# A change to a kernel

A Trainium2 kernel in raw Bass. Each change is traced through the code before it is run; then its result is given, and at the end why.

## The inputs

From the reference program:

~~~python
kernel_name = 'mk_adaln_d1_jaxref_r8_ff96c9'
~~~

The reference program's inputs, by name, type and shape:

~~~text
L0_attn_x: float32 [16, 256, 128]
L0_attn_w_q: float32 [128, 128]
L0_attn_w_k: float32 [128, 128]
L0_attn_w_v: float32 [128, 128]
L0_attn_w_o: float32 [128, 128]
L0_ffn_k0: bool [256, 512]
L0_ffn_k1: bool [512, 512]
L0_ffn_k2: bool [512, 128]
L0_ffn_s0: float32 []
L0_ffn_s1: float32 []
L0_ffn_s2: float32 []
L0_c: float32 [16, 128]
L0_wmod: float32 [128, 768]
~~~

## The kernel

This version passes the check below. Parts that the changes do not touch are left out, as marked.

~~~python
import concourse.bass as bass
from concourse import mybir
from contextlib import ExitStack
import numpy as np
BATCHES, SEQ, EMB, HEADS = 16, 256, 128, 16
HEAD_DIM = EMB // HEADS
HIDDEN = 512
LANES = 128
TILES = SEQ // LANES
PARTS = 3
PRODUCTS = [(0, 0), (0, 1), (0, 2), (1, 0), (1, 1), (2, 0)]
SHARED = (4, 5)
# ... lines 13 to 17 left out
QUADS = HEADS // QUAD
# ... lines 19 to 21 left out
QUAD_AT = TILES * QUAD * BLOCK
# ... lines 23 to 25 left out
GROUP = 4
GROUPS = BATCHES * TILES // GROUP
BLOCKS = HIDDEN // LANES
STEPS = HEADS // 2
LEAD = 4
# ... lines 31 to 39 stand in the diff
        self.slot, self.pair = k % RING, k % 2
        self.known = k if isinstance(turn, int) else None
    def plus(self, d):
        return Batch(self.turn, self.k + d)
    def exists(self):
        return self.known is None or 0 <= self.known < BATCHES
    def number(self):
        return self.turn * RING + self.k
    def count(self, each, extra):
        return self.turn * (RING * each) + (self.k * each + extra)
    def in_slot(self, each):
        return self.turn * each + (self.k // RING + 1) * each
    def early(self):
        return self.known is not None and self.known < PROLOGUE
def wait(engine, sem, value):
    if not isinstance(value, int) or value > 0:
        engine.wait_ge(sem, value)
def adaln_block(nc: bass.Bass, x, wq, wk, wv, wo, rope, eye, pick, c_t, wmod, k0, k1, k2, scales, gate_rows, out):
# ... lines 58 to 62 left out
    with ctx:
        def sb(name, shape, dt=f32):
            return ctx.enter_context(nc.sbuf_tensor(name, shape, dt))
        def ps(name, shape):
            return ctx.enter_context(nc.psum_tensor(name, shape, f32))
        def sem(name):
            return ctx.enter_context(nc.semaphore(name))
        X = sb("X", [LANES, BATCHES, TILES, EMB])
# ... lines 71 to 80 left out
        MOD = sb("MOD", [EMB, 6, BATCHES])
        PICK = sb("PICK", [LANES, 2, LANES])
        GATE = sb("GATE", [EMB, 4, 2, BATCHES])
        SCALE = sb("SCALE", [LANES, 3])
        SIGN = sb("SIGN", [LANES, 2])
        SIGN2 = sb("SIGN2", [LANES, 2, 2])
        SIZE = sb("SIZE", [LANES, 5])
# ... lines 88 to 103 left out
        VS = [sb(f"VS{r}", [LANES, QUADS * V_STEP]) for r in range(RING)]
# ... lines 105 to 118 left out
        U0 = sb("U0", [EMB, 2, HIDDEN], u8)
        U1 = sb("U1", [LANES, BLOCKS, HIDDEN], u8)
        U2 = sb("U2", [LANES, BLOCKS, EMB], u8)
        W0 = sb("W0", [EMB, HIDDEN], f32r)
        W1 = sb("W1", [LANES, BLOCKS, HIDDEN], f32r)
        W2 = sb("W2", [LANES, BLOCKS, EMB], f32r)
        FBN = sb("FBN", [LANES, GROUP, 6])
        FMV = sb("FMV", [LANES, GROUP, 2])
# ... lines 127 to 133 stand in the diff
        LO = [sb(f"LO{n}", [LANES, BLOCKS, GROUP * LANES], f32r) for n in range(2)]
        FY = sb("FY", [EMB, 2, SEQ])
        OUT = sb("OUT", [LANES, GROUP, EMB])
        S1 = [ps(f"S1{n}", [LANES, 2, TILES, SEQ]) for n in range(2)]
        S2 = [ps(f"S2{n}", [LANES, TILES, SEQ]) for n in range(2)]
        OT = ps("OT", [LANES, 2, SEQ])
        P = ps("P", [LANES, 2 * SEQ])
        MT_PSUM = P[:, 0:SEQ // 2].bitcast(bf16)
        S1_BANKS = [S1[n][:, a, :, :].rearrange("p t k -> p (t k)") for n in range(2) for a in range(2)]
        S2_BANKS = [S2[n][:, :, :].rearrange("p t k -> p (t k)") for n in range(2)]
# ... lines 144 to 146 left out
        x_loaded = [sem(f"x_loaded{n}") for n in range(5)]
        eye_loaded, wqk_loaded, wv_loaded, wo_loaded = sem("eye_loaded"), sem("wqk_loaded"), sem("wv_loaded"), sem("wo_loaded")
        pick_loaded = sem("pick_loaded")
        gates_loaded, rope_loaded = sem("gates_loaded"), sem("rope_loaded")
        mod_loaded = sem("mod_loaded")
        ffn_loaded = sem("ffn_loaded")
        npart_set = sem("npart_set")
        ones_set, eyeb_set, one_set = sem("ones_set"), sem("eyeb_set"), sem("one_set")
        row_ones_set = [sem(f"row_ones_set{n}") for n in range(RING)]
        c_exp, silu_step, mod_ready, mod_step = sem("c_exp"), sem("silu_step"), sem("mod_ready"), sem("mod_step")
        mod_copied = sem("mod_copied")
        bn_ready, stats_ready, rstd_ready, var_ready, ln_step = sem("bn_ready"), sem("stats_ready"), sem("rstd_ready"), sem("var_ready"), sem("ln_step")
        xhat_ready, xT_ready, hT_ready = sem("xhat_ready"), sem("xT_ready"), sem("hT_ready")
        swapped = sem("swapped")
        q_ready, k_ready, v_ready, v_copied = sem("q_ready"), sem("k_ready"), sem("v_ready"), sem("v_copied")
        turned_q, turned_k, sum_ready = sem("turned_q"), sem("turned_k"), sem("sum_ready")
        part1, rest_ready, part2, part3 = sem("part1"), sem("rest_ready"), sem("part2"), sem("part3")
        stack_ready = [sem(f"stack_ready{n}") for n in range(RING)]
        mrows_ready = [sem(f"mrows_ready{n}") for n in range(RING)]
        norow_set = sem("norow_set")
        s1_ready, max_ready, mpart_step, mparts_ready = sem("s1_ready"), sem("max_ready"), sem("mpart_step"), sem("mparts_ready")
        mT_ready, mT_copied = sem("mT_ready"), sem("mT_copied")
        s2_ready, exp_ready, pv_ready, ot_copied = sem("s2_ready"), sem("exp_ready"), sem("pv_ready"), sem("ot_copied")
        y_turned, rden_ready, y_normed = sem("y_turned"), sem("rden_ready"), sem("y_normed")
        yT_ready, yT_copied, o_ready, x1_ready = sem("yT_ready"), sem("yT_copied"), sem("o_ready"), sem("x1_ready")
# ... lines 172 to 181 stand in the diff
        def stacked(b):
            first = 16 * STACK_DMAS
            return b.in_slot(first + 16) - 16
        X_CHUNKS = [0, 1, 2, 4, 8, 16]
        def projection_bank(b, which):
            return START[which] if b.early() else P
        def value_columns(r, first, last):
            blocks = VS[r][:, :].rearrange("p (q n) -> p q n", q=QUADS)[:, :, 0:QUAD_AT]
            return blocks.rearrange("p q (n x) -> p q n x", x=BLOCK)[:, :, :, first:last]
        def value_block(r, quad, t, c):
# ... lines 192 to 198 stand in the diff
            if layer == 0 and not (isinstance(g, int) and g == 0):
                f = (4, 0, 1, 2)[f]
            return FBANKS[f]
        block = ctx.enter_context(nc.Block())
        @block.sync
        def _(sp):
            def load_x(n):
                sp.dma_start(X[:, X_CHUNKS[n]:X_CHUNKS[n + 1]], x_v[:, X_CHUNKS[n]:X_CHUNKS[n + 1]]).then_inc(x_loaded[n], 16)
# ... lines 207 to 215 left out
            sp.dma_start(WMOD[:, 2 * EMB:6 * EMB], wmod[:, 2 * EMB:6 * EMB]).then_inc(gates_loaded, 16)
            sp.dma_start(SCALE[:, :], scales.to_broadcast([LANES, 3])).then_inc(gates_loaded, 16)
# ... lines 218 to 222 left out
            sp.dma_start(U0[:, :, :], k0.rearrange("(s p) n -> p s n", s=2)).then_inc(ffn_loaded, 16)
            sp.dma_start(U1[:, :, :], k1.rearrange("(s p) n -> p s n", s=BLOCKS)).then_inc(ffn_loaded, 16)
            sp.dma_start(U2[:, :, :], k2.rearrange("(s p) n -> p s n", s=BLOCKS)).then_inc(ffn_loaded, 16)
# ... lines 226 to 252 left out
            def iteration(b):
                prep, following = b.plus(3), b.plus(1)
                if prep.exists():
                    if b.known is None or prep.known >= RING:
                        clear_max_rows(prep)
                    swap(prep)
                if b.known == 0:
                    load_gates()
                if following.exists():
                    max_rows(following)
                if prep.exists():
                    whole_stack(prep)
# ... lines 265 to 279 left out
        def _(pool):
# ... lines 281 to 294 left out
            def normalise(b):
# ... lines 296 to 299 left out
                xs = X[:, b.known, :, :] if b.known is not None else X[:, bass.ds(b.number(), 1), :, :].rearrange("p o t e -> p (o t) e")
# ... lines 301 to 312 left out
            def rotate_and_split(b):
# ... lines 314 to 323 left out
                pool.tensor_tensor(REST[:, :, :], QK[:, :, :], QKP[b.pair][:, :, 0, :], ALU.subtract).then_inc(rest_ready, 1)
                wait(pool, rest_ready, b.count(1, 1))
                wait(pool, part2, b.count(1, 1))
                pool.tensor_tensor(QKP[b.pair][:, :, 2, :], REST[:, :, :], QKP[b.pair][:, :, 1, :],
                                   ALU.subtract).then_inc(part3, 1)
# ... lines 329 to 334 left out
            def second_part(b):
                pool.tensor_tensor(QKP[b.pair][:, :, 1, :], QK[:, :, :], QKP[b.pair][:, :, 0, :],
                                   ALU.subtract).then_inc(part2, 1)
            def split_max(b):
                wait(pool, max_ready, b.count(STEPS, STEPS))
# ... lines 340 to 344 left out
                pool.tensor_tensor(part[:, :, :, 0, :], nm, NZERO[:, :, :, :], ALU.add).then_inc(mpart_step, 1)
                wait(pool, mpart_step, b.count(3, 1))
                pool.tensor_tensor(NREST[:, :, :, :], nm, part[:, :, :, 0, :], ALU.subtract).then_inc(mpart_step, 1)
                wait(pool, mpart_step, b.count(3, 2))
                pool.tensor_tensor(part[:, :, :, 1, :], NREST[:, :, :, :], NZERO[:, :, :, :], ALU.add).then_inc(mpart_step, 1)
                wait(pool, mpart_step, b.count(3, 3))
                pool.tensor_tensor(part[:, :, :, 2, :], NREST[:, :, :, :], part[:, :, :, 1, :],
                                   ALU.subtract).then_inc(mparts_ready, 1)
            def gate_weights(b):
                wait(pool, o_ready, b.count(1, 0))
                ga = GA[:, b.known, :] if b.known is not None else GA[:, bass.ds(b.number(), 1), :].rearrange("p o e -> p (o e)")
                pool.tensor_tensor(WOG[:, :], WO[:, :], ga, ALU.mult).then_inc(wog_ready, 1)
            def iteration(b):
                tail, following, prep, ahead = b.plus(-1), b.plus(1), b.plus(3), b.plus(4)
                if tail.exists():
# ... lines 360 to 369 stand in the diff
                pool.wait_ge(f_stats, g + 1)
                if not isinstance(g, int) or g > 0:
                    pool.wait_ge(f_xhat, g)
                pool.tensor_tensor(FLN[:, 0, :], FMV[:, :, 1], CONST[:, 1, :], ALU.add).then_inc(f_ln_step, 1)
                pool.wait_ge(f_ln_step, g * 3 + 1)
                pool.tensor_tensor(FLN[:, 1, :], FLN[:, 0, :], CONST[:, 0, :], ALU.pow).then_inc(f_ln_step, 1)
                pool.wait_ge(f_ln_step, g * 3 + 2)
                pool.tensor_tensor(FLN[:, 2, :], FMV[:, :, 0], FLN[:, 1, :], ALU.mult).then_inc(f_ln_step, 1)
                pool.wait_ge(f_ln_step, g * 3 + 3)
                pool.tensor_tensor(FLN[:, 3, :], FLN[:, 2, :], CONST[:, 2, :], ALU.mult).then_inc(f_ln, 1)
            def h_low(g):
# ... lines 381 to 386 stand in the diff
            deviation(Batch(0, 0))
            pool.memset(NPART[:, :, :], 0.0).then_inc(npart_set, 1)
            pool.memset(NZERO[:, :, :, :], 0.0).then_inc(npart_set, 1)
            deviation(Batch(0, 1))
# ... lines 391 to 403 left out
            iteration(Batch(0, 0))
            pool.wait_ge(wo_loaded, 16)
            pool.wait_ge(ga_loaded, 16)
# ... lines 407 to 425 stand in the diff
        @block.scalar
        def _(act):
            act.wait_ge(mod_loaded, 32)
# ... lines 429 to 432 left out
            def modulate(b):
                wait(act, xT_ready, b.count(1, 1))
                if b.known == 0:
                    act.wait_ge(mod_step, 2)
                act.activation(HT[:, :], P[:, 0:SEQ], ACT.Identity, bias=col(MOD, 0, b),
                               scale=col(MOD, 1, b)).then_inc(hT_ready, 1)
# ... lines 439 to 442 left out
            def copy_gates():
                act.wait_ge(gates_turned, 1)
                act.activation(GROWS[:, :], P[0:BATCHES, 0:EMB], ACT.Copy).then_inc(grows_copied, 1)
                act.wait_ge(grows_copied, 1)
                act.dma_start(gate_rows, GROWS[:, :]).then_inc(grows_stored, 16)
            def copy_v(b):
# ... lines 449 to 458 left out
            def copy_ot(b):
# ... lines 460 to 462 left out
            def copy_yt(b):
                wait(act, yT_ready, b.count(1, 1))
                wait(act, o_ready, b.count(1, 0))
                act.activation(YT[:, :], P[:, 0:SEQ], ACT.Copy).then_inc(yT_copied, 1)
            def copy_mt(b):
# ... lines 468 to 472 left out
            def iteration(b):
                tail, following, prep, ahead = b.plus(-1), b.plus(1), b.plus(3), b.plus(4)
                for s in range(STEPS):
                    exps(b, 2 * s)
                    exps(b, 2 * s + 1)
                    if tail.exists():
                        if s == ACT_AT["copy_ot"]:
                            copy_ot(tail)
                        if s == ACT_AT["copy_yt"]:
                            copy_yt(tail)
                    elif s == ACT_AT["copy_yt"]:
                        copy_gates()
                    if prep.exists() and s == ACT_AT["copy_v"]:
                        copy_v(prep)
                    if following.exists() and s == ACT_AT["copy_mt"]:
# ... lines 488 to 495 stand in the diff
                    act.wait_ge(f_hlo, g)
                for u in range(2):
                    n = g * 2 + u
                    c = slice(n, n + 1) if isinstance(g, int) else bass.ds(n, 1)
                    ins = act.activation(FH[:, u, :], turned_bank(g)[:, u * SEQ:(u + 1) * SEQ], ACT.Identity,
                                         bias=MOD[:, 3, c], scale=MOD[:, 4, c])
                ins.then_inc(f_hT, 1)
            def f_relu(g, layer, kb):
                act.wait_ge(block_ready, g * 8 + (4 * layer + kb + 1))
                act.activation(HI[layer][:, kb, :], layer_bank(g, layer, kb), ACT.Relu).then_inc(hi_ready, 1)
# ... lines 506 to 551 left out
            copy_mt(Batch(0, 0))
            iteration(Batch(0, 0))
            with act.Fori(0, 2) as turn:
                for j in range(RING):
                    iteration(Batch(turn, 1 + j))
            for b in range(9, BATCHES):
# ... lines 558 to 570 stand in the diff
                f_group(g, True)
            f_group(GROUPS - 1, False)
        @block.vector
        def _(dve):
            def at(b):
                return b.known if b.known is not None else bass.ds(b.number(), 1)
            def statistics(b):
# ... lines 578 to 580 left out
                for t in range(TILES):
                    dve.bn_stats(BN[:, t, :], X[:, at(b), t, :]).then_inc(bn_ready, 1)
# ... lines 583 to 597 left out
            def modulation_first():
                dve.wait_ge(mod_ready, 1)
                dve.tensor_copy(MOD[:, 0, :], MOD_PSUM[:, 0:BATCHES]).then_inc(mod_step, 1)
                dve.tensor_scalar(MOD[:, 1, :], MOD_PSUM[:, BATCHES:2 * BATCHES], 1.0, None, ALU.add).then_inc(mod_step, 1)
            def gates():
                dve.wait_ge(mod_copied, 1)
                dve.tensor_scalar(GATE[:, 0], MOD[:, 2:6:3, :], -1.0, None, ALU.mult)
                dve.tensor_scalar(GATE[:, 1], MOD[:, 2:6:3, :], 0.0, 2.0, ALU.is_ge, ALU.mult).then_inc(mod_step, 1)
                dve.wait_ge(mod_step, 3)
                dve.tensor_tensor(GATE[:, 2], MOD[:, 2:6:3, :], GATE[:, 0], ALU.max).then_inc(mod_step, 1)
                dve.wait_ge(mod_step, 4)
                dve.tensor_scalar(GATE[:, 3], GATE[:, 2], 0.25, None, ALU.max)
# ... lines 610 to 631 stand in the diff
                wait(dve, sum_ready, b.count(1, 0))
                dve.tensor_tensor(TURNED[:, 0, :], projection_bank(b, "q"), ROPE[:, 0, :], ALU.mult).then_inc(turned_q, 1)
            def turn_k(b):
                wait(dve, k_ready, b.count(1, 1))
                dve.tensor_tensor(TURNED[:, 1, :], projection_bank(b, "k"), ROPE[:, 1, :], ALU.mult).then_inc(turned_k, 1)
            def turn_qk(b):
# ... lines 638 to 641 left out
                dve.tensor_tensor(TURNED[:, :, :].rearrange("p a (r t) -> p a r t", r=2), qk,
                                  ROPE[:, :, :].rearrange("p a (r t) -> p a r t", r=2), ALU.mult).then_inc(turned_k, 1)
            def maxima(b, j):
# ... lines 645 to 647 left out
                dve.tensor_reduce(NMAX[:, b.pair, :, :, j].rearrange("p t a -> p a t"), S1[j % 2][:, :, :, :], AX.X, ALU.max,
                                  negate=True).then_inc(max_ready, 1)
            def normalise_y(b):
# ... lines 651 to 655 left out
                dve.tensor_tensor(YN[:, :, :].rearrange("p t (h d) -> p (t h) d", d=HEAD_DIM), y[:, :, 0:HEAD_DIM],
                                  RDEN[:, :, :].rearrange("p t h -> p (t h)").unsqueeze(2).to_broadcast(
                                      [LANES, TILES * HEADS, HEAD_DIM]), ALU.mult).then_inc(y_normed, 1)
            def add_attention(b):
                wait(dve, o_ready, b.count(1, 1))
                xs = X[:, at(b), :, :] if b.known is not None else X[:, at(b), :, :].rearrange("p o t e -> p (o t) e")
                dve.tensor_tensor(xs, P[:, 0:SEQ].rearrange("p (t e) -> p t e", t=TILES), xs,
                                  ALU.add).then_inc(x1_ready, 1)
            def iteration(b):
                tail, prep, ahead = b.plus(-1), b.plus(3), b.plus(5)
                for s in range(STEPS):
                    m = b.plus(1 + (s + LEAD) // STEPS)
                    if ahead.exists() and s == DVE_AT["statistics"] + 1:
                        ready_to_aggregate(ahead)
                    if m.exists():
                        maxima(m, (s + LEAD) % STEPS)
                    if prep.exists() and s == DVE_AT["turn"]:
                        turn_qk(prep)
                    if ahead.exists() and s == DVE_AT["statistics"]:
                        statistics(ahead)
                    if tail.exists():
                        if s == DVE_AT["y"]:
                            normalise_y(tail)
                        if s == DVE_AT["add"]:
                            add_attention(tail)
                    if ahead.exists() and s == DVE_AT["statistics"] + 1:
# ... lines 682 to 712 stand in the diff
            def f_statistics(g):
                if not isinstance(g, int) or g > 0:
                    dve.wait_ge(f_ln, g)
                for t in range(GROUP):
                    ins = dve.bn_stats(FBN[:, t, :], XF[:, tile_at(g, t), :])
                ins.then_inc(f_bn, 1)
            def f_aggregate(g):
                for t in range(GROUP):
                    ins = dve.bn_aggr(FMV[:, t, :], FBN[:, t, :])
                ins.then_inc(f_stats, 1)
            def f_normalise(g):
                dve.wait_ge(f_ln, g + 1)
                if not isinstance(g, int) or g > 0:
                    dve.wait_ge(f_xT, g)
                for t in range(GROUP):
                    ins = dve.tensor_scalar(FXH[:, t:t + 1, :], XF[:, tile_at(g, t), :], FLN[:, 1, t:t + 1],
                                            FLN[:, 3, t:t + 1], ALU.mult, ALU.add)
                ins.then_inc(f_xhat, 1)
# ... lines 731 to 747 stand in the diff
                dve.wait_ge(y_back, g + 1)
                if not isinstance(g, int) or g > 0:
                    dve.wait_ge(out_stored, g * 16)
                dve.tensor_tensor(OUT[:, :, :], OT[:, :, :].rearrange("p a (t e) -> p (a t) e", e=EMB),
                                  XF[:, tile_at(g, 0, GROUP), :], ALU.add).then_inc(out_ready, 1)
            def f_group(g, ahead):
# ... lines 754 to 760 left out
                if ahead > 1:
                    f_statistics(g + 2)
                    dve.wait_ge(f_bn, g + 3)
# ... lines 764 to 770 left out
            def sum_parts(b):
                wait(dve, turned_k, b.count(1, 1))
                wait(dve, part2, b.count(1, 0))
                dve.tensor_tensor(QK[:, :, :], TURNED[:, :, 0:SEQ], TURNED[:, :, SEQ:2 * SEQ],
                                  ALU.add).then_inc(sum_ready, 1)
            def rest_part(b):
# ... lines 777 to 779 left out
                dve.tensor_tensor(REST[:, :, :], QK[:, :, :], QKP[b.pair][:, :, 0, :], ALU.subtract).then_inc(rest_ready, 1)
            def third_part(b):
                wait(dve, rest_ready, b.count(1, 1))
                wait(dve, part2, b.count(1, 1))
                dve.tensor_tensor(QKP[b.pair][:, :, 2, :], REST[:, :, :], QKP[b.pair][:, :, 1, :],
                                  ALU.subtract).then_inc(part3, 1)
# ... lines 786 to 789 left out
            first, second, third, fourth = (Batch(0, n) for n in range(4))
# ... lines 791 to 796 left out
            dve.tensor_tensor(SILU[:, 0, :], SILU[:, 2, :], CT[:, :], ALU.mult).then_inc(silu_step, 1)
# ... lines 798 to 826 left out
            iteration(Batch(0, 0))
            with dve.Fori(0, 2) as turn:
                for j in range(RING):
                    iteration(Batch(turn, 1 + j))
# ... lines 831 to 850 stand in the diff
            f_group(GROUPS - 2, 1)
            f_group(GROUPS - 1, 0)
            f_output(GROUPS - 1)
        @block.tensor
        def _(pe):
# ... lines 856 to 861 left out
            def turn_x(b):
# ... lines 863 to 867 left out
                else:
                    wait(pe, x1_ready, b.count(1, -4))
# ... lines 870 to 884 left out
            def project_v(b):
# ... lines 886 to 889 left out
                else:
                    wait(pe, yT_copied, b.count(1, -PROLOGUE))
# ... lines 892 to 897 left out
            def scores_for_max(b, j, a):
# ... lines 899 to 901 left out
                if a == 1:
                    wait(pe, max_ready, b.count(STEPS, j - 1))
# ... lines 904 to 918 left out
            def turn_max(b):
                wait(pe, mparts_ready, b.count(1, 1))
                if b.known == 0:
                    pe.wait_ge(hT_ready, PROLOGUE + 1)
                    pe.wait_ge(eyeb_set, 1)
                elif b.plus(2).exists():
# ... lines 925 to 930 stand in the diff
                ins.then_inc(mT_ready, 1)
            def weigh_values(b, quad):
                wait(pe, exp_ready, b.count(HEADS, QUAD * quad + QUAD))
# ... lines 934 to 948 left out
            def turn_y(b):
                wait(pe, ot_copied, b.count(1, 1))
                if b.plus(4).exists():
# ... lines 952 to 957 stand in the diff
                        ins = pe.transpose(P[:, at:at + LANES], OTS[:, part, t * LANES:(t + 1) * LANES], PICK[:, part, :])
                ins.then_inc(y_turned, 1)
            def turn_y_back(b):
                wait(pe, y_normed, b.count(1, 1))
                for t in range(TILES):
                    ins = pe.transpose(P[:, t * LANES:(t + 1) * LANES], YN[:, t, :], EYE[:, :])
                ins.then_inc(yT_ready, 1)
            def project_out(b):
                wait(pe, wog_ready, b.count(1, 1))
                wait(pe, yT_copied, b.count(1, 1))
# ... lines 968 to 973 left out
            def turn_gates():
                pe.wait_ge(turned_k, PROLOGUE + 1)
                pe.wait_ge(mod_step, 6)
                pe.transpose(P[0:BATCHES, 0:EMB], MOD[:, 2, :], EYE[:, :]).then_inc(gates_turned, 1)
            def iteration(b):
                tail, following, prep, ahead = b.plus(-1), b.plus(1), b.plus(3), b.plus(4)
                for s in range(STEPS):
                    m, j = b.plus(1 + (s + LEAD) // STEPS), (s + LEAD) % STEPS
                    shifted_scores(b, 2 * s)
                    if m.exists():
                        scores_for_max(m, j, 1)
                    shifted_scores(b, 2 * s + 1)
                    if m.exists():
                        scores_for_max(m, j, 0)
                    if prep.exists() and s == PE_AT["qk"]:
                        project_qk(prep)
                    if tail.exists():
                        if s == PE_AT["last_values"]:
                            weigh_values(tail, 3)
                        if s == PE_AT["turn_y"]:
                            turn_y(tail)
                    elif s == PE_AT["gates"]:
                        turn_gates()
                    if s in PE_AT["values"]:
                        weigh_values(b, PE_AT["values"].index(s))
                    if tail.exists():
                        if s == PE_AT["turn_y_back"]:
                            turn_y_back(tail)
                        if s == PE_AT["out"]:
                            project_out(tail)
                    if prep.exists() and s == PE_AT["v"]:
                        project_v(prep)
                    if following.exists() and s == PE_AT["turn_max"]:
# ... lines 1007 to 1021 stand in the diff
                    pe.wait_ge(f_hT, g)
                for t in range(GROUP):
                    ins = pe.transpose(turned_bank(g)[:, t * LANES:(t + 1) * LANES], FXH[:, t, :], EYE[:, :])
# ... lines 1025 to 1030 stand in the diff
                    if f > 0 and not (isinstance(g, int) and g == 0):
                        pe.wait_ge(lo_ready, g * 8 + (f - 4))
# ... lines 1033 to 1048 stand in the diff
                for kb in range(BLOCKS):
                    pe.wait_ge(lo_ready, g * 8 + (kb + 5))
                    pe.matmul(P[:, :], W2[:, kb, :], HI[1][:, kb, :], start=(kb == 0), stop=False)
                    ins = pe.matmul(P[:, :], W2[:, kb, :], LO[1][:, kb, :], start=False, stop=(kb == BLOCKS - 1))
# ... lines 1053 to 1072 left out
            for n in range(PROLOGUE):
# ... lines 1074 to 1085 left out
                if n == 1:
                    pe.wait_ge(gates_loaded, 32)
# ... lines 1088 to 1103 left out
            with pe.Fori(0, 2) as turn:
                for j in range(RING):
                    iteration(Batch(turn, 1 + j))
            for b in range(9, BATCHES):
# ... lines 1108 to 1123 stand in the diff
                f_group(g, True)
            f_group(GROUPS - 1, False)
            f_turn_back(GROUPS - 1)
def rope_table():
# ... lines 1128 to 1145 left out
        pick.append(np.eye(LANES, dtype=np.float32)[:, order])
# ... lines 1147 to 1180 left out
~~~

## The check

Each version is built for the chip and then run in the instruction-level simulator with its race detector on. The run must end, and the outputs must be finite and agree with the reference within bounds. A version can fail by a data race, a semaphore race, a deadlock, NaN or inf, wrong values, a read of memory that it has not written, or a refusal by the build. The simulator fills memory that was never written with NaN and refuses most reads of bytes that still belong to an earlier tile. The race detector takes semaphore waits and drains, with what follows from them, as order. Queue order serves between TensorE's matmuls and transposes, except in the row-tile case below; on another engine it does not order a compute instruction's write after an earlier compute instruction's read, whatever the distance. It also counts as data races, when nothing orders them, two engines on one PSUM bank and 32-partition quadrant, reads included; two matmuls from different row tiles of one tiling mode into one bank and quadrant; and two Pool instructions in which different Q7 cores both read or both write the same 16 partitions, the cores being counted from each operand's start partition. A wait on an engine's compute instruction covers its earlier compute instructions. Most reads of SBUF or PSUM bytes last written under another tensor's name are refused, padding included.

## Change 1, to the kernel above

~~~diff
--- before.py
+++ after.py
@@ -31,9 +31,16 @@
 PROLOGUE = 3
 FIRST_X = 4
 PE_AT = dict(qk=0, values=(3, 5, 7), last_values=1, turn_y=2, turn_y_back=3, v=4, turn_max=5, out=6, turn_x=7, gates=3)
-ACT_AT = dict(copy_ot=1, copy_yt=3, copy_v=4, copy_mt=5, modulate=7, f_mod=7)
+ACT_AT = dict(copy_ot=1, copy_yt=3, copy_v=4, copy_mt=5, modulate=7)
 DVE_AT = dict(turn=0, statistics=5, y=2, add=6)
-FIRST_AT = dict(blocks=(4, 4, 5, 6))
+LAST = BATCHES - 1
+SIGNS, WIDE, NARROW = 9, 10, 11
+STATISTICS_AT = {0: (LAST - 4, 5), 1: (LAST - 3, 5), 2: (LAST, 3)}
+TURN_AT = {0: (LAST - 2, 4), 1: (LAST, 0)}
+HIGH_AT = {0: (LAST - 2, 5), 1: (LAST, 1)}
+LAYER0_STEP = 4
+LAYER1_AT = {0: ((0, 0, 4),), 2: ((1, 0, 2),), 4: ((1, 2, 4), (2, 0, 2)), 6: ((2, 2, 4),)}
+SPLIT1_AT = {1: 0, 5: 1, 7: 2}
 class Batch:
     def __init__(self, turn, k):
         self.turn, self.k = turn, k
@@ -127,7 +134,7 @@
         FLN = sb("FLN", [LANES, 4, GROUP])
         FXH = sb("FXH", [LANES, GROUP, EMB])
         FH = sb("FH", [EMB, 2, SEQ])
-        WDIFF = sb("WDIFF", [EMB, HIDDEN])
+        WDIFF = sb("WDIFF", [EMB, 2, HIDDEN])
         FHHI = sb("FHHI", [EMB, 2 * SEQ], f32r)
         FHLO = sb("FHLO", [EMB, 2 * SEQ], f32r)
         HI = [sb(f"HI{n}", [LANES, BLOCKS, GROUP * LANES], f32r) for n in range(2)]
@@ -172,10 +179,11 @@
         gates_turned, grows_copied, wog_ready = sem("gates_turned"), sem("grows_copied"), sem("wog_ready")
         grows_stored, ga_loaded = sem("grows_stored"), sem("ga_loaded")
         fw_ready = sem("fw_ready")
+        f_scaled = sem("f_scaled")
         f_bn, f_stats, f_ln_step, f_ln = sem("f_bn"), sem("f_stats"), sem("f_ln_step"), sem("f_ln")
         f_xhat, f_xT, f_hT, f_hhi, f_hlo = sem("f_xhat"), sem("f_xT"), sem("f_hT"), sem("f_hhi"), sem("f_hlo")
         sign_step, wdiff_ready = sem("sign_step"), sem("wdiff_ready")
-        block_ready, hi_ready, lo_ready = sem("block_ready"), sem("hi_ready"), sem("lo_ready")
+        block_ready, hi_first, hi_ready, lo_ready = sem("block_ready"), sem("hi_first"), sem("hi_ready"), sem("lo_ready")
         y_ready, y_gated, y_back, out_ready, out_stored = (sem("y_ready"), sem("y_gated"), sem("y_back"),
                                                            sem("out_ready"), sem("out_stored"))
         STACK_DMAS = len(PRODUCTS)
@@ -192,7 +200,7 @@
             at = QUAD_AT * quad + BLOCK * (QUAD * t + c) + (USED * quad if quad == PACKED else 0)
             return VS[r][:, at:at + BLOCK]
         def turned_bank(g):
-            return S1_BANKS[3] if isinstance(g, int) and g == 0 else S2_BANKS[1]
+            return P if isinstance(g, int) and g in TURN_AT else S2_BANKS[1]
         def x_chunk(b):
             return max(n for n in range(5) if X_CHUNKS[n] <= b)
         def layer_bank(g, layer, f):
@@ -360,10 +368,25 @@
                     gate_weights(tail)
                 if ahead.exists():
                     normalise(ahead)
-                if b.known == BATCHES - 2:
+                if b.known == SIGNS:
+                    signs()
+                if b.known == WIDE:
+                    wide_weights()
+                if b.known == NARROW:
+                    narrow_weights()
+                if b.known == LAST - 3:
                     f_norm(0)
+                if b.known == LAST - 2:
+                    f_normalise(0)
+                if b.known == LAST - 1:
+                    f_normalise(1)
                 if following.exists():
                     split_max(following)
+                if b.known == LAST - 2:
+                    f_norm(1)
+                    h_low(0)
+                if b.known == LAST:
+                    h_low(1)
                 if prep.exists():
                     rotate_and_split(prep)
             def f_norm(g):
@@ -381,6 +404,41 @@
                 pool.wait_ge(f_hhi, g + 1)
                 pool.tensor_tensor(FHLO[:, :], FH[:, :, :].rearrange("p a t -> p (a t)"),
                                    FHHI[:, :].bitcast(f32), ALU.subtract).then_inc(f_hlo, 1)
+            def f_normalise(g):
+                pool.wait_ge(f_ln, g + 1)
+                if g > 0:
+                    pool.wait_ge(f_xT, g)
+                xs = X[:, :, :, :].rearrange("p b t e -> p (b t) e")[:, g * GROUP:(g + 1) * GROUP, :]
+                column = [FLN[:, n, :].unsqueeze(2).to_broadcast([LANES, GROUP, EMB]) for n in range(4)]
+                pool.tensor_tensor(FXH[:, :, :], xs, column[1], ALU.mult).then_inc(f_scaled, 1)
+                pool.wait_ge(f_scaled, g + 1)
+                pool.tensor_tensor(FXH[:, :, :], FXH[:, :, :], column[3], ALU.add).then_inc(f_xhat, 1)
+            def signs():
+                pool.wait_ge(gates_loaded, 32)
+                pool.wait_ge(mod_step, 6)
+                pool.tensor_scalar(MOD[:, 4, :], MOD[:, 4, :], 1.0, None, ALU.add)
+                pool.tensor_scalar(SIGN[:, :], SCALE[:, 0:2], 0.0, 2.0, ALU.is_ge, ALU.mult).then_inc(sign_step, 1)
+                pool.wait_ge(sign_step, 1)
+                pool.tensor_scalar(SIGN[:, :], SIGN[:, :], -1.0, None, ALU.add).then_inc(sign_step, 1)
+                pool.wait_ge(sign_step, 2)
+                pool.tensor_tensor(SIZE[:, 0:2], SCALE[:, 0:2], SIGN[:, :], ALU.mult)
+                pool.tensor_scalar(SIGN2[:, 0, :], SIGN[:, :], 2.0, None, ALU.mult)
+                pool.tensor_scalar(SIGN2[:, 1, :], SIGN[:, :], -1.0, None, ALU.mult).then_inc(sign_step, 1)
+                pool.wait_ge(sign_step, 3)
+                pool.tensor_scalar(SIZE[:, 2:3], SIZE[:, 0:1], SIZE[:, 1:2], 8.0, ALU.mult, ALU.mult).then_inc(sign_step, 1)
+                pool.wait_ge(sign_step, 4)
+                pool.tensor_tensor(SIZE[:, 3:4], SIZE[:, 2:3], SCALE[:, 2:3], ALU.mult).then_inc(sign_step, 1)
+                pool.wait_ge(sign_step, 5)
+                pool.tensor_scalar(MOD[:, 5, :], MOD[:, 5, :], SIZE[:, 3:4], None, ALU.mult).then_inc(mod_step, 1)
+            def wide_weights():
+                pool.wait_ge(ffn_loaded, 48)
+                pool.tensor_scalar(W1[:, :, :], U1[:, :, :], SIGN2[:, 0, 1:2], SIGN2[:, 1, 1:2],
+                                   ALU.mult, ALU.add).then_inc(fw_ready, 1)
+                pool.tensor_scalar(W2[:, :, :], U2[:, :, :], 2.0, -1.0, ALU.mult, ALU.add).then_inc(fw_ready, 1)
+            def narrow_weights():
+                pool.tensor_scalar(WDIFF[:, :, :], U0[:, :, :], SIGN[:, 0:1], None, ALU.mult).then_inc(wdiff_ready, 1)
+                pool.wait_ge(wdiff_ready, 1)
+                pool.tensor_tensor(W0[:, :], WDIFF[:, 0, :], WDIFF[:, 1, :], ALU.subtract).then_inc(fw_ready, 1)
             pool.memset(ST[0][:, :, 0, :].bitcast(f32), 0.0)
             pool.memset(ST[0][:, :, 1, :].bitcast(f32), TWO_BF16_ONES).then_inc(row_ones_set[0], 1)
             pool.wait_ge(row_ones_set[0], 1)
@@ -407,19 +465,9 @@
             with pool.Fori(0, 2) as turn:
                 for j in range(RING):
                     iteration(Batch(turn, 1 + j))
-            for b in range(9, 14):
+            for b in range(9, BATCHES):
                 iteration(Batch(0, b))
-            pool.wait_ge(ffn_loaded, 48)
-            pool.wait_ge(sign_step, 5)
-            pool.tensor_scalar(W1[:, :, :], U1[:, :, :], SIGN2[:, 0, 1:2], SIGN2[:, 1, 1:2],
-                               ALU.mult, ALU.add).then_inc(fw_ready, 1)
-            pool.tensor_scalar(W2[:, :, :], U2[:, :, :], 2.0, -1.0, ALU.mult, ALU.add).then_inc(fw_ready, 1)
-            iteration(Batch(0, 14))
-            h_low(0)
-            iteration(Batch(0, 15))
-            f_norm(1)
-            gate_weights(Batch(0, 15))
-            h_low(1)
+            gate_weights(Batch(0, LAST))
             with pool.Fori(2, GROUPS) as g:
                 f_norm(g)
                 h_low(g)
@@ -488,8 +536,9 @@
                         copy_mt(following)
                     if ahead.exists() and s == ACT_AT["modulate"]:
                         modulate(ahead)
-                    if b.known == BATCHES - 2 and s == ACT_AT["f_mod"]:
-                        f_mod(0)
+                    for g in TURN_AT:
+                        if (b.known, s) == TURN_AT[g]:
+                            f_mod(g)
             def f_mod(g):
                 act.wait_ge(f_xT, g + 1)
                 if not isinstance(g, int) or g > 0:
@@ -558,13 +607,9 @@
                 iteration(Batch(0, b))
             last = Batch(0, BATCHES - 1)
             copy_ot(last)
-            f_mod(1)
-            f_relu(0, 1, 0)
+            f_relu(1, 0, 0)
             copy_yt(last)
-            f_relu(0, 1, 1)
-            f_relu(0, 1, 2)
-            f_relu(0, 1, 3)
-            for kb in range(BLOCKS):
+            for kb in range(1, BLOCKS):
                 f_relu(1, 0, kb)
             f_gate(0)
             with act.Fori(1, GROUPS - 1) as g:
@@ -610,22 +655,6 @@
                 dve.tensor_scalar(GATE[:, 0], GATE[:, 1], -1.0, None, ALU.add).then_inc(mod_step, 1)
                 dve.wait_ge(mod_step, 5)
                 dve.tensor_tensor(MOD[:, 2:6:3, :], GATE[:, 0], GATE[:, 3], ALU.mult).then_inc(mod_step, 1)
-            def signs():
-                dve.tensor_scalar(MOD[:, 4, :], MOD[:, 4, :], 1.0, None, ALU.add)
-                dve.tensor_scalar(SIGN[:, :], SCALE[:, 0:2], 0.0, 2.0, ALU.is_ge, ALU.mult).then_inc(sign_step, 1)
-                dve.wait_ge(sign_step, 1)
-                dve.tensor_scalar(SIGN[:, :], SIGN[:, :], -1.0, None, ALU.add).then_inc(sign_step, 1)
-                dve.wait_ge(sign_step, 2)
-                dve.tensor_tensor(SIZE[:, 0:2], SCALE[:, 0:2], SIGN[:, :], ALU.mult)
-                dve.tensor_scalar(SIGN2[:, 0, :], SIGN[:, :], 2.0, None, ALU.mult)
-                dve.tensor_scalar(SIGN2[:, 1, :], SIGN[:, :], -1.0, None, ALU.mult).then_inc(sign_step, 1)
-                dve.wait_ge(sign_step, 3)
-                dve.tensor_scalar(SIZE[:, 2:3], SIZE[:, 0:1], SIZE[:, 1:2], 8.0, ALU.mult, ALU.mult).then_inc(sign_step, 1)
-                dve.wait_ge(sign_step, 4)
-                dve.tensor_tensor(SIZE[:, 3:4], SIZE[:, 2:3], SCALE[:, 2:3], ALU.mult).then_inc(sign_step, 1)
-                dve.wait_ge(sign_step, 5)
-                dve.wait_ge(mod_step, 6)
-                dve.tensor_scalar(MOD[:, 5, :], MOD[:, 5, :], SIZE[:, 3:4], None, ALU.mult).then_inc(mod_step, 1)
             def turn_q(b):
                 wait(dve, q_ready, b.count(1, 1))
                 wait(dve, part1, b.count(1, 0))
@@ -682,31 +711,22 @@
                         aggregate(ahead)
                     if b.known == 0 and s == 1:
                         gates()
-                    if b.known == BATCHES - 3 and s == 0:
-                        signs()
-                    if b.known == BATCHES - 3 and s == 4:
-                        weights()
-                    if b.known == BATCHES - 2:
-                        if s == 0:
-                            dve.wait_ge(x1_ready, 4)
-                            f_statistics(0)
-                        if s == 1:
-                            dve.wait_ge(f_bn, 1)
-                            f_aggregate(0)
-                        if s == 4:
-                            f_normalise(0)
-                        if s == 5:
-                            f_statistics(1)
-                        if s == 7:
-                            dve.wait_ge(f_bn, 2)
-                            f_aggregate(1)
-                    if b.known == BATCHES - 1:
-                        if s == 0:
-                            h_high(0)
-                        for f in range(BLOCKS):
-                            if s == FIRST_AT["blocks"][f]:
-                                high(0, 0, f)
-                                low(0, 0, f)
+                    for g, (batch, step) in STATISTICS_AT.items():
+                        if (b.known, s) == (batch, step):
+                            dve.wait_ge(x1_ready, 2 * (g + 1))
+                            f_statistics(g)
+                        if (b.known, s) == (batch, step + 1):
+                            dve.wait_ge(f_bn, g + 1)
+                            f_aggregate(g)
+                    if b.known == LAST - 1 and s >= LAYER0_STEP:
+                        high(0, 0, s - LAYER0_STEP)
+                        low(0, 0, s - LAYER0_STEP)
+                    if b.known == LAST and s in SPLIT1_AT:
+                        high(0, 1, SPLIT1_AT[s])
+                        low(0, 1, SPLIT1_AT[s])
+                    for g in HIGH_AT:
+                        if (b.known, s) == HIGH_AT[g]:
+                            h_high(g)
             def tile_at(g, t, n=1):
                 return slice(g * GROUP + t, g * GROUP + t + n) if isinstance(g, int) else bass.ds(g * GROUP + t, n)
             XF = X[:, :, :, :].rearrange("p b t e -> p (b t) e")
@@ -731,17 +751,14 @@
             def h_high(g):
                 dve.wait_ge(f_hT, g + 1)
                 dve.tensor_copy(FHHI[:, :], FH[:, :, :].rearrange("p a t -> p (a t)")).then_inc(f_hhi, 1)
-            def weights():
-                dve.wait_ge(ffn_loaded, 48)
-                dve.wait_ge(sign_step, 5)
-                dve.tensor_tensor(WDIFF[:, :], U0[:, 0, :], U0[:, 1, :], ALU.subtract).then_inc(wdiff_ready, 1)
-                dve.wait_ge(wdiff_ready, 1)
-                dve.tensor_scalar(W0[:, :], WDIFF[:, :], SIGN[:, 0:1], None, ALU.mult).then_inc(fw_ready, 1)
             def high(g, layer, kb):
                 dve.wait_ge(block_ready, g * 8 + (4 * layer + kb + 1))
-                dve.tensor_scalar(HI[layer][:, kb, :], layer_bank(g, layer, kb), 0.0, None, ALU.max).then_inc(hi_ready, 1)
+                dve.tensor_scalar(HI[layer][:, kb, :], layer_bank(g, layer, kb), 0.0, None, ALU.max).then_inc(hi_first, 1)
             def low(g, layer, kb):
-                dve.wait_ge(hi_ready, g * 8 + (4 * layer + kb + 1))
+                if isinstance(g, int) and g == 0:
+                    dve.wait_ge(hi_first, 4 * layer + kb + 1)
+                else:
+                    dve.wait_ge(hi_ready, g * 8 + (4 * layer + kb - 7))
                 dve.scalar_tensor_tensor(LO[layer][:, kb, :], layer_bank(g, layer, kb), 0.0, HI[layer][:, kb, :].bitcast(f32),
                                          ALU.max, ALU.subtract).then_inc(lo_ready, 1)
             def f_output(g):
@@ -831,20 +848,14 @@
             for b in range(9, BATCHES):
                 iteration(Batch(0, b))
             last = Batch(0, BATCHES - 1)
-            f_normalise(1)
+            high(0, 1, 3)
+            low(0, 1, 3)
             normalise_y(last)
-            low(0, 1, 0)
-            h_high(1)
-            dve.wait_ge(x1_ready, BATCHES - 1)
-            f_statistics(2)
-            dve.wait_ge(f_bn, 3)
-            low(0, 1, 1)
-            f_aggregate(2)
+            low(1, 0, 0)
+            low(1, 0, 1)
+            low(1, 0, 2)
+            low(1, 0, 3)
             add_attention(last)
-            low(0, 1, 2)
-            low(0, 1, 3)
-            for kb in range(BLOCKS):
-                low(1, 0, kb)
             dve.wait_ge(x1_ready, BATCHES)
             with dve.Fori(1, GROUPS - 2) as g:
                 f_group(g, 2)
@@ -925,6 +936,8 @@
                     wait(pe, v_copied, b.count(1, 3))
                 else:
                     wait(pe, yT_copied, b.count(1, -1))
+                if b.known == TURN_AT[0][0] + 1:
+                    pe.wait_ge(f_hT, 1)
                 for t in range(TILES):
                     ins = pe.transpose(MT_PSUM[:, t * LANES:(t + 1) * LANES],
                                        NPART[:, t, :], EYEB[:, :])
@@ -952,6 +965,8 @@
                     wait(pe, turned_k, b.count(1, 5))
                 else:
                     wait(pe, x1_ready, b.count(1, 0))
+                if b.known == TURN_AT[1][0] - 1:
+                    pe.wait_ge(f_hT, 2)
                 for t in range(TILES):
                     for part in range(2):
                         at = (t * HEADS + part * PACKED * QUAD) * USED
@@ -1007,15 +1022,19 @@
                         turn_max(following)
                     if ahead.exists() and s == PE_AT["turn_x"]:
                         turn_x(ahead)
-                    if b.known == BATCHES - 2 and s == PE_AT["turn_x"]:
-                        pe.wait_ge(max_ready, STEPS * BATCHES)
+                    if (b.known, s) == TURN_AT[0]:
+                        pe.wait_ge(yT_copied, LAST - 2)
                         f_turn(0)
-                    if b.known == BATCHES - 1:
-                        if s == FIRST_AT["blocks"][0]:
-                            pe.wait_ge(fw_ready, 3)
-                        for f in range(BLOCKS):
-                            if s == FIRST_AT["blocks"][f]:
-                                f_layer0(0, (f,))
+                    if (b.known, s) == TURN_AT[1]:
+                        pe.wait_ge(x1_ready, LAST - 1)
+                        f_turn(1)
+                    if b.known == LAST - 1 and s >= LAYER0_STEP:
+                        f = s - LAYER0_STEP
+                        pe.wait_ge(max_ready, STEPS * BATCHES - (1 if f < 2 else 0))
+                        f_layer0(0, (f,))
+                    if b.known == LAST:
+                        for f, first, end in LAYER1_AT.get(s, ()):
+                            f_layer1(0, f, range(first, end))
             def f_turn(g):
                 pe.wait_ge(f_xhat, g + 1)
                 if not isinstance(g, int) or g > 0:
@@ -1025,6 +1044,8 @@
                 ins.then_inc(f_xT, 1)
             def f_layer0(g, blocks=range(BLOCKS)):
                 if 0 in blocks:
+                    if isinstance(g, int) and g == 0:
+                        pe.wait_ge(fw_ready, 3)
                     pe.wait_ge(f_hhi, g + 1)
                     pe.wait_ge(f_hlo, g + 1)
                 for f in blocks:
@@ -1033,16 +1054,17 @@
                     w = W0[:, f * LANES:(f + 1) * LANES]
                     pe.matmul(layer_bank(g, 0, f), w, FHHI[:, :], start=True, stop=False)
                     pe.matmul(layer_bank(g, 0, f), w, FHLO[:, :], start=False, stop=True).then_inc(block_ready, 1)
-            def f_layer1(g, f):
+            def f_layer1(g, f, blocks=range(BLOCKS)):
                 if f == 0 and not (isinstance(g, int) and g == 0):
                     pe.wait_ge(lo_ready, g * 8 + 2)
-                for kb in range(BLOCKS):
+                for kb in blocks:
                     if f == 0:
                         pe.wait_ge(lo_ready, g * 8 + (kb + 1))
                     w = W1[:, kb, f * LANES:(f + 1) * LANES]
                     pe.matmul(layer_bank(g, 1, f), w, HI[0][:, kb, :], start=(kb == 0), stop=False)
                     ins = pe.matmul(layer_bank(g, 1, f), w, LO[0][:, kb, :], start=False, stop=(kb == BLOCKS - 1))
-                ins.then_inc(block_ready, 1)
+                if BLOCKS - 1 in blocks:
+                    ins.then_inc(block_ready, 1)
             def f_layer2(g):
                 if not isinstance(g, int) or g > 0:
                     pe.wait_ge(y_gated, g)
@@ -1108,16 +1130,15 @@
                 iteration(Batch(0, b))
             last = Batch(0, BATCHES - 1)
             weigh_values(last, 3)
+            f_layer1(0, 3)
             pe.wait_ge(exp_ready, HEADS * BATCHES)
-            f_turn(1)
-            f_layer1(0, 0)
+            f_layer0(1, (0,))
             turn_y(last)
-            f_layer1(0, 1)
+            f_layer0(1, (1,))
+            f_layer0(1, (2,))
             turn_y_back(last)
-            f_layer1(0, 2)
+            f_layer0(1, (3,))
             project_out(last)
-            f_layer1(0, 3)
-            f_layer0(1)
             pe.wait_ge(x1_ready, BATCHES)
             f_layer2(0)
             with pe.Fori(1, GROUPS - 1) as g:
~~~

### Trace

**Step 1. The hunks in order.**
- Constants: `SIGNS, WIDE, NARROW = 9, 10, 11`; `STATISTICS_AT` gives (11,5), (12,5), (15,3). `TURN_AT` gives (13,4), (15,0), `HIGH_AT` (13,5), (15,1). `LAYER1_AT` and `SPLIT1_AT` place layer 1.
- `WDIFF` becomes [128, 2, 512], 2 KiB more per partition.
- Semaphores `f_scaled` and `hi_first` are added.
- `turned_bank` gives `P` for groups 0 and 1.
- Pool gains `signs`, `wide_weights`, `narrow_weights` and `f_normalise` for groups 0 and 1; its tail is reordered.
- Scalar: `f_mod(0)` moves from batch 14 to batch 13, `f_mod(1)` moves from the tail inside the batches, and layer 1 of group 0 leaves it.
- Vector loses the weight work; all of group 0's splits are on it.
- PE: two extra `f_hT` waits, earlier turns, layer 0 in batch 14, layer 1 in slices through batch 15, and a new tail.

**Step 2. Does `signs` on Pool read settled data?** `mod_step` gets 2 from `modulation_first` and reaches 6 at the last multiply in `gates`. Pool waits for 6 and for `gates_loaded` 32, the total PE also waits for. `SIGN` is rewritten after `sign_step` 1, read after 2, `SIGN2` and `SIZE[0:2]` complete under 3, `SIZE[2]` under 4, `SIZE[3]` under 5. Only then does `MOD[:, 5]` change and `mod_step` become 7. The increment from the second engine follows the wait on 6, so the counts stay ordered. All operands are SBUF and start at partition 0, so each core touches only its own partitions.

**Step 3. Weights.** `wide_weights` waits `ffn_loaded` 48, three loads of 16. In `narrow_weights`, sign times each half goes to `WDIFF`, `wdiff_ready` 1 is awaited, and the difference goes to `W0`. That equals the old (U0a − U0b)·sign. `fw_ready` becomes 1, 2, 3 on Pool alone, and `f_layer0(0, (0,))` waits for 3. The SBUF total cannot be formed from the printed lines; the growth is 2 KiB.

**Step 4. Statistics and norm.** Vector at (11,5) waits `x1_ready` 2, covering batches 0 and 1, and aggregates at (11,6). Pool batch 12 runs `f_norm(0)`, reaching `f_ln` 1. Group 1's statistics at (12,5) wait `f_ln` 1, which lies before any blocking Pool work of batch 13. Group 2 at (15,3) waits `x1_ready` 6 and `f_ln` 2. Reuse of `FBN` is ordered because `f_ln` g follows Pool's wait on `f_stats` g. `f_norm(1)` overwrites `FLN` after `f_xhat` 1, which follows both readers in `f_normalise(0)`.

**Step 5. `f_normalise` on Pool.** x times `FLN[1]` is followed by `f_scaled` g+1, then the add of `FLN[3]` in place. This gives x·rstd − mean·rstd, as before. Group 1 waits `f_xT` 1 before overwriting `FXH`. Vector's first later call, g = 2, waits `f_xT` 2, which PE raises only after `f_xhat` 2, so the switch of incrementing engine is ordered.

**Step 6. Can P be overwritten while live by `f_turn(0)`?** At (13,4) PE waits `yT_copied` 13, batch 12's copy, at Scalar (13,3). Its producer `turn_y_back(12)` is PE (13,3), so the wait can be met. No `project_qk` or `project_v` follows, since batch 16 does not exist. The next P writer is `turn_max(14)` at (13,5), with the new `f_hT` 1 wait under `b.known == 14`. Scalar's `f_mod(0)` at (13,4) needs only `f_xT` 1 and exps already fed. The reader is therefore finished.

**Step 7. The same for `f_turn(1)`.** At (15,0) `x1_ready` 14 means `add_attention(13)` at (14,6) has read P. `f_xhat` 2 comes from Pool batch 14. The next P writer is `turn_y(14)` at (15,2), guarded by `f_hT` 2. `f_mod(1)` rewrites `FH` after `f_hlo` 1, which itself follows `f_hhi` 1. Both old readers of `FH` are covered.

**Step 8. Layer 0 of group 0.** PE (14,4..7). The last maxima, j = 6 and 7 of batch 15, count 127 and 128 and read `S1[0]` and `S1[1]`. The waits are 127 for f < 2 and 128 for the rest. This fits if `FBANKS[0:4]` are the S1 banks in order; that line is left out. `f_hhi` 1 comes from Vector (13,5), `f_hlo` 1 from Pool batch 13. Pool's `h_low(0)` waits for Vector (13,5), which waits for Scalar (13,4), PE (13,4), and Pool's earlier `f_normalise(0)`. No cycle forms.

**Step 9. Layer 1 slices.** f = 0 at (15,0) waits `lo_ready` 1 to 4, so all four banks are drained before f = 1, 2, 3 reuse them. The slices are f=1: 0–2 at s 2 and 2–4 at s 4; f=2: 0–2 at s 4 and 2–4 at s 6. Each bank sees one `start` at kb 0 and no other group between, so the Trainium skill's PSUM page, on `first_mm` clearing a whole bank, raises no trouble: different banks are used. `block_ready` reaches 5, 6, 7, 8 at s 0, 4, 6 and the tail; Vector consumes at s 1, 5, 7 and the tail.

**Step 10. `hi_first` and `hi_ready`.** Group 0 needs hi_first 1..8 and Vector gives them in that order. For group 1, layer 0, `low` waits 8 + kb − 7 = 1..4, while Scalar's first `f_relu(1,0,0)` makes 1. Group 1 layer 1 gives 5..8, and group 7, layer 1, kb 3 waits 56 + 0 = 56 of 56. The offsets agree.

**Step 11. `FHHI`, `FHLO` and `HI[0]` reuse.** `h_high(1)` at (15,1) follows Vector's wait on `block_ready` 4, after PE's last read of `FHHI`. `h_low(1)` follows `f_hhi` 2 and inherits that order for `FHLO`. `f_relu(1,0,0)` waits `block_ready` 9, issued after `f_layer1(0,3)`. The tensor engine page says matmuls complete in program order, so `HI[0]` is free.

**Step 12. Could the tail deadlock?** PE: layer 1 f 3, exp 256, layer 0 of group 1 block 0, `turn_y`, blocks 1, 2 (lo_ready 5, 6), `turn_y_back`, block 3 (lo_ready 7), `project_out`. Vector: split (0,1,3) needs block 8, then `normalise_y`, then `low(1,0,0)` needs `hi_ready` 1. Scalar: `copy_ot`, relu on block_ready 9, `copy_yt`, relus 10, 11, 12. `turn_y_back` needs only `normalise_y`, placed before the lows. `project_out` needs Pool's `gate_weights(15)`, after `h_low(1)` at f_hhi 2. `add_attention` comes last on Vector. Every wait points backward.

**Step 13. Weighing.** No fault was found. The riskiest access is `f_turn(1)` writing all of P in batch 15, closed by `pe.wait_ge(x1_ready, LAST - 1)` before it and `pe.wait_ge(f_hT, 2)` after it. The remaining risk lies in hidden lines: the `FBANKS` order, the space total, and any unseen wait on `hi_ready`. The forecast is a pass.

Verdict before the run: it passes the check (chance of passing: 83 in 100).

### Result

The version passed the check. It also gave the right result on a Trainium2 chip.

## Why change 1 passed

A near version failed with a semaphore race:

~~~text
SemaphoreRace: Activation (I-1786) increments semaphore 192:hi_ready from 8 to 9 and is not ordered after DVE (I-2607)'s wait for it >= 6, which can be met by DVE (I-2605) (incremented it to 6) and also by this update: on hardware the wait may pass after either.
~~~

From that version to this one:

~~~diff
--- before.py
+++ after.py
@@ -184,5 +184,5 @@
         f_xhat, f_xT, f_hT, f_hhi, f_hlo = sem("f_xhat"), sem("f_xT"), sem("f_hT"), sem("f_hhi"), sem("f_hlo")
         sign_step, wdiff_ready = sem("sign_step"), sem("wdiff_ready")
-        block_ready, hi_ready, lo_ready = sem("block_ready"), sem("hi_ready"), sem("lo_ready")
+        block_ready, hi_first, hi_ready, lo_ready = sem("block_ready"), sem("hi_first"), sem("hi_ready"), sem("lo_ready")
         y_ready, y_gated, y_back, out_ready, out_stored = (sem("y_ready"), sem("y_gated"), sem("y_back"),
                                                            sem("out_ready"), sem("out_stored"))
@@ -754,7 +754,10 @@
             def high(g, layer, kb):
                 dve.wait_ge(block_ready, g * 8 + (4 * layer + kb + 1))
-                dve.tensor_scalar(HI[layer][:, kb, :], layer_bank(g, layer, kb), 0.0, None, ALU.max).then_inc(hi_ready, 1)
+                dve.tensor_scalar(HI[layer][:, kb, :], layer_bank(g, layer, kb), 0.0, None, ALU.max).then_inc(hi_first, 1)
             def low(g, layer, kb):
-                dve.wait_ge(hi_ready, g * 8 + (4 * layer + kb + 1))
+                if isinstance(g, int) and g == 0:
+                    dve.wait_ge(hi_first, 4 * layer + kb + 1)
+                else:
+                    dve.wait_ge(hi_ready, g * 8 + (4 * layer + kb - 7))
                 dve.scalar_tensor_tensor(LO[layer][:, kb, :], layer_bank(g, layer, kb), 0.0, HI[layer][:, kb, :].bitcast(f32),
                                          ALU.max, ALU.subtract).then_inc(lo_ready, 1)
~~~

Group 0's splits are done by Vector and group 1's first relus by Scalar, and the two overlap. `f_relu(1, 0, 0)` needs only `block_ready` 9. PE raises that after `f_layer1(0, 3)` and `f_layer0(1, (0,))`, whose printed waits (`f_hhi` 2, `f_hlo` 2) are met without Vector having passed its later splits of group 0.

In the near version `high` also incremented `hi_ready`. Vector's wait for 6 is the one in `low(0, 1, 1)`, since 4 + 1 + 1 = 6. The message says DVE's own increment to 6 or the Activation increment, shown as 8 to 9 (likely `f_relu(1, 0, 0)`), could meet it. A wait met by the wrong increment would let `low` read `HI[1][:, 1, :]` before `high` finished.

Here `high` increments `hi_first`, and group 0's `low` waits `hi_first` at `4 * layer + kb + 1`, so 1 to 8, which only Vector raises. In the printed lines `hi_ready` then belongs to Scalar's `f_relu` alone. Group 1, layer 0 waits 8 + kb − 7, so 1 to 4, and group 7's last wait is 56 + 7 − 7 = 56, equal to seven groups of eight relus. The rule, that a wait must not be satisfiable by an increment ordered neither after the wait nor after the increments it counted, fits the message and the stated check. This version passed the check and gave the right result on a chip.

The trace in hindsight. Step 10 decided it: it recounted `hi_first` 1 to 8, and `hi_ready` 1 to 4 and 56 of 56. It gave each semaphore's incrementing engine but did not ask what one shared semaphore would have allowed, namely Scalar's increment reaching Vector's wait early. Step 12 shows that overlap in the tail without linking it to step 10.



Step 8 rested on the unprinted `FBANKS` order, step 3 left the space total open, step 5 took the first later `f_normalise` from left-out lines, and step 13 left open an unseen wait on `hi_ready`. The passing run settles these for the check. The run on the chip adds a right result there.

To carry over. When work of one pipeline stage is split between two engines that both signal per-block progress, check for each wait whether the other engine's increment could meet it early, and after separating the semaphores recount every offset from the first group to the last.
